# A change to a kernel

A Trainium2 kernel in raw Bass. Each change is traced through the code before it is run; then its result is given, and at the end why.

## The inputs

The reference program's inputs, by name, type and shape:

~~~text
x: float32 [8, 1024, 64]
adj: float32 [8, 1024, 1024]
nodemask: bool [8, 1024]
L0_gnn_W1: float32 [64, 128]
L0_gnn_b1: float32 [128]
L0_gnn_W2: float32 [128, 64]
L0_gnn_b2: float32 [64]
~~~

## The kernel

This version passes the check below. Parts that the changes do not touch are left out, as marked.

~~~python
import concourse.bass as bass
from concourse import mybir
from contextlib import ExitStack
FP32 = mybir.dt.float32
FP16 = mybir.dt.float16
BF16 = mybir.dt.bfloat16
I32 = mybir.dt.int32
ALU = mybir.AluOpType
ACT = mybir.ActivationFunctionType
AX = mybir.AxisListType
NETWORKS = {
    3: [(0, 2), (0, 1), (1, 2)],
    4: [(0, 2), (1, 3), (0, 1), (2, 3), (1, 2)],
    5: [(0, 3), (1, 4), (0, 2), (1, 3), (0, 1), (2, 4), (1, 2), (3, 4), (2, 3)],
# ... lines 15 to 20 stand in the diff
         (3, 12), (13, 14), (4, 8), (7, 11), (1, 2), (1, 4), (7, 13), (2, 8), (11, 14), (2, 4), (5, 6),
         (9, 10), (11, 13), (3, 8), (7, 12), (6, 8), (10, 12), (3, 5), (7, 9), (3, 4), (5, 6), (7, 8),
# ... lines 23 to 26 left out
def network_steps(slots, spares):
    wanted = set(range(top_rank(slots) + 1))
    kept = []
    wires = min(n for n in NETWORKS if n >= slots)
# ... lines 31 to 35 left out
    at = list(range(slots))
    free = list(range(slots, slots + spares))
# ... lines 38 to 55 left out
def quantile_gnn(nc, x, adj, nodemask, W1, b1, W2, b2, out):
    B, N, C = x.shape
    H = W1.shape[1]
    P = 128
    T = N // P
    NT = B * T
    BIG = 1e30
    LIST, SHORT = 16, 8
    FOLD = 4
# ... lines 65 to 67 left out
    PAIRS = T // 2
# ... lines 69 to 71 left out
    TOPS = 16
    RANKS = 12
    CH = 1
    NRING = 4
    NSIGN = 12
    NY = 2
    NB = 4
    UP = 4096.0
# ... lines 80 to 86 stand in the diff
             ("list", 6), ("list", 7), ("sort", 2), ("sort", 3)]
    group_of = {b: (g, i) for g, bs in enumerate(GROUPS) for i, b in enumerate(bs)}
# ... lines 89 to 96 stand in the diff
        at = HALF * (g % 2)
        for k in range(NK):
            slots, spares, n = class_shape(g, k)
            size = (slots + 1 + spares) * n * C
            need = max([i + 1 for i, (a, z) in enumerate(taken_parts) if a < at + size and at < z], default=0)
# ... lines 102 to 109 stand in the diff
        col, fill = 0, 0
        for k in range(NK):
# ... lines 112 to 114 left out
            fill, col = fill + n, col + n
            assert fill <= T
            if k in CUTS[g]:
                n_chunk, fill = n_chunk + 1, 0
# ... lines 119 to 125 stand in the diff
        if kind == "list":
# ... lines 127 to 129 left out
    uses.append(("finish", GROUPS[-1][0]))
    use_of = {u: i for i, u in enumerate(uses)}
# ... lines 132 to 138 stand in the diff
    ctx = ExitStack()
    with ctx:
        def sb(name, shape, dt):
            return ctx.enter_context(nc.sbuf_tensor(name, shape, dt))
        def sem(name):
            return ctx.enter_context(nc.semaphore(name))
# ... lines 145 to 148 left out
        arena = sb("arena", [P, ARENA], FP32)
        top_hot = sb("top_hot", [P, FOLD, T, P], FP16)
# ... lines 151 to 160 stand in the diff
        h1_sb = sb("h1_sb", [H, 2, HALF_N], FP32)
        yb = sb("yb", [P, NY, T, C], FP32)
        xr = sb("xr", [P, NY, T, C], FP32)
        acc = sb("acc", [P, NT], FP32)
        accc = sb("accc", [P, T], FP32)
        dcol = sb("dcol", [P, T, DEG], FP16)
# ... lines 167 to 172 stand in the diff
        ent_bit = sb("ent_bit", [P, FOLD, T, SHORT], I32)
        cand = sb("cand", [P, T, FOLD, SHORT], FP32)
# ... lines 175 to 180 left out
        top_list = sb("top_list", [P, 4, LIST], FP32)
        top_tmp = sb("top_tmp", [P, LIST], FP32)
# ... lines 183 to 189 stand in the diff
        ksum = sb("ksum", [P, T], FP32)
        keep = sb("keep", [P, T, 3, SHORT], FP32)
        kept = sb("kept", [P, T, SHORT], FP32)
        lists = sb("lists", [P, T, LIST], FP32)
# ... lines 194 to 196 left out
        flags = sb("flags", [P, B, 4, T], FP32)
# ... lines 198 to 201 left out
        scale = sb("scale", [P, NT], FP32)
        shift = sb("shift", [P, NT], FP32)
        ident = sb("ident", [P, P], FP32)
# ... lines 205 to 207 left out
        ones_h = sb("ones_h", [P, P], FP16)
# ... lines 209 to 222 stand in the diff
        b2s = sb("b2s", [1, HT * C], FP32)
# ... lines 224 to 226 left out
        padrow = sb("padrow", [1, C], FP32)
        root = sb("root", [P, 1], FP32)
        ps = ctx.enter_context(nc.psum_tensor("ps", [P, 8, 512], FP32))
        fold_ps = ps[:, 0:2, :].rearrange("p a (s n) -> p a s n", n=NF)
        moved_ps = ps[:, 2:4, 0:4 * RW].rearrange("p a (r w) -> p a r w", w=RW)
        pos_ps = ps[:, 2, 4 * RW:4 * RW + T * DEG].rearrange("p (t k) -> p t k", t=T)
        all_ps = ps[:, (PAIRS + 1) % 2, 0:3 * TOPS].rearrange("p (a k) -> p a k", a=3)
# ... lines 234 to 244 left out
        g_at = 3 * T * N // 2
        g_ones = arena[:, g_at:g_at + N // 2].bitcast(BF16)
        g_flip = arena[:, g_at + N // 2:g_at + N].bitcast(BF16)
# ... lines 248 to 256 stand in the diff
        oT_ps = h1_ps[0:C, :]
        y_ps = ps[:, 6, :].rearrange("p (t c) -> p t c", t=T)
        def wires(g, k):
            slots, spares, n = class_shape(g, k)
            a = places[g, k][0]
            return arena[:, a:a + (slots + 1 + spares) * n * C].rearrange(
                "p (s t c) -> p s t c", s=slots + 1 + spares, t=n)
# ... lines 264 to 267 left out
        pad_out = [sem(f"pad_out{b}") for b in range(B)]
        pool_step = sem("pool_step")
        consts_made = sem("consts_made")
# ... lines 271 to 275 left out
        folded = sem("folded")
# ... lines 277 to 286 left out
        spread_ready = sem("spread_ready")
        idx_ready = sem("idx_ready")
# ... lines 289 to 291 left out
        weights_ready = sem("weights_ready")
# ... lines 293 to 300 left out
        table_stored = [sem(f"table_stored{b}") for b in range(B)]
        rows_stored = sem("rows_stored")
        gathered = {(g, k): sem(f"gathered{g}_{k}") for g in range(len(GROUPS)) for k in range(NK)}
        sorted_ready = sem("sorted_ready")
        weighed = sem("weighed")
# ... lines 306 to 311 stand in the diff
        hidden = sem("hidden")
# ... lines 313 to 346 left out
        g_fin_ready = sem("g_fin_ready")
# ... lines 348 to 354 stand in the diff
            return top_rank(CLASSES[k][2] + 1) + 1
# ... lines 356 to 359 left out
        def half_no(b, half):
            return 2 * finish_order.index(b) + half
# ... lines 362 to 370 stand in the diff
            if use == 0:
                return
            kind, b = uses[use - 1]
# ... lines 374 to 386 left out
        def _(sp):
            sp.dma_start(xh[:, 0:T, :], x_t[:, 0:T, :]).then_inc(x_in, 16)
            def load_adj(c):
                if c >= NRING:
                    sp.wait_ge(signed, (c - NRING + 1) * CH)
# ... lines 392 to 395 left out
            sp.dma_start(mask8[:, :], nodemask.rearrange("b (t p) -> (b t) p", p=P)).then_inc(small_in, 16)
            sp.dma_start(w1s[0:C, :], W1).then_inc(small_in, 16)
            sp.dma_start(w1s[C:2 * C, :], W1).then_inc(small_in, 16)
            sp.dma_start(b1s[:, :], b1.rearrange("(h a) -> h a", a=1)).then_inc(small_in, 16)
            sp.dma_start(w2s[:, :], W2).then_inc(small_in, 16)
            for i in range(HT):
                sp.dma_start(b2s[:, i * C:(i + 1) * C], b2.rearrange("(a c) -> a c", a=1)).then_inc(small_in, 16)
            sp.wait_ge(pads_made, 1)
            def reload_x(b):
                n = finish_order.index(b)
                if n >= NY:
                    sp.wait_ge(fin_ready, n - NY + 1)
                sp.dma_start(xr[:, n % NY, :, :], x_t[:, b * T:(b + 1) * T, :]).then_inc(xr_in[n % NY], 16)
            def store(b):
                n = finish_order.index(b)
                sp.wait_ge(fin_ready, n + 1)
                sp.dma_start(out_t[:, b * T:(b + 1) * T, :], yb[:, n % NY, :, :]).then_inc(out_done[n % NY], 16)
            def store_half(b, half):
                n = finish_order.index(b)
                cut = slice(half * HT, (half + 1) * HT)
                sp.wait_ge(fin_ready, half_no(b, half) - halves_before_group(LATE) + finish_order.index(GROUPS[LATE][0]) + 1)
                sp.dma_start(out_t[:, b * T + half * HT:b * T + (half + 1) * HT, :],
                             yb[:, n % NY, cut, :]).then_inc(out_done[n % NY], 16)
            for c in range(NRING, NT // CH):
                if c == T // CH + NRING:
                    sp.wait_ge(x_in, 16)
                    sp.dma_start(xh[:, T:NT, :], x_t[:, T:NT, :]).then_inc(x_in, 16)
                if c == (NT - T // 2) // CH:
                    for b in GROUPS[0]:
                        reload_x(b)
                    for b in GROUPS[0]:
                        store(b)
# ... lines 428 to 434 stand in the diff
                for b in bs:
# ... lines 436 to 441 left out
            with sp.If(general_taken(sp) > 0):
                sp.wait_ge(all_stored, 1)
                with sp.Fori(0, B) as b:
                    sp.dma_start(g_h, h_rows_t[:, bass.ds(b * T, T), :]).then_inc(g_h_in, 16)
                    sp.dma_start(g_x, x_t[:, bass.ds(b * T, T), :]).then_inc(g_h_in, 16)
                    for i in range(T):
                        sp.wait_ge(g_adj_used, b * T + i + 1)
                        sp.dma_start(g_adj, adj_t[:, bass.ds(b * T + i, 1), :].rearrange(
                            "p t n -> p (t n)")).then_inc(g_adj_in, 16)
                    sp.wait_ge(g_hT_out, b + 1)
                    sp.dma_start(h_turned[bass.ds(b, 1), :, :].rearrange("b c n -> c (b n)"),
                                 g_oT).then_inc(g_hT_stored, 16)
                    sp.wait_ge(g_hT_stored, 16 * (b + 1))
                    sp.sem_inc(g_passed, 1)
                    with sp.Fori(0, C) as c:
                        sp.wait_ge(g_chan_done, b * C + c + 1)
                        sp.dma_start(g_row, h_turned[bass.ds(b, 1), bass.ds(c, 1), :].rearrange(
                            "b c n -> (b c) n").partition_broadcast(P)).then_inc(g_row_in, 16)
                    sp.wait_ge(g_fin_ready, b + 1)
                    sp.dma_start(out_t[:, bass.ds(b * T, T), :], g_fin).then_inc(g_out_done, 16)
                    sp.wait_ge(g_out_done, 16 * (b + 1))
                    sp.sem_inc(g_passed, 1)
        @block.gpsimd
        def _(pool):
            pool.memset(eyes[:, :, :], 0.0).then_inc(pool_step, 1)
            pool.memset(key_rows[:, :, :], 0.0).then_inc(pool_step, 1)
# ... lines 468 to 483 stand in the diff
            pool.affine_select(out=tri[:, :], in_=tri[:, :], compare_op=ALU.is_ge, fill=0.0, base=0,
                               pattern=[[-1, P]], channel_multiplier=1).then_inc(consts_made, 1)
# ... lines 486 to 492 left out
            pool.affine_select(out=ident[:, :], in_=ident[:, :], compare_op=ALU.not_equal, fill=1.0, base=0,
# ... lines 494 to 501 stand in the diff
                pool.memset(taushare[:, q:q + 1], tau * share)
# ... lines 503 to 536 stand in the diff
            tally = {}
            def note(ins, s=None):
                s = dve_step if s is None else s
                tally[id(s)] = tally.get(id(s), 0) + 1
                ins.then_inc(s, 1)
                return s, tally[id(s)]
            def step(ins, s=None):
                dve.wait_ge(*note(ins, s))
            def over(ap, shape):
                return ap.unsqueeze(2).to_broadcast(shape)
# ... lines 547 to 575 left out
            def top_entries(b, i):
                u = unit_no(b, i)
                dve.wait_ge(folded, u + 1)
# ... lines 579 to 604 left out
            def list_rows(b, hot_made):
                s = b % 2
                cut = slice(b * T, (b + 1) * T)
                dve.wait_ge(*hot_made)
# ... lines 609 to 614 stand in the diff
                    hot = make_hot(use, t, posd[:, t:t + 1])
                dve.wait_ge(*hot)
# ... lines 617 to 639 left out
            def list_top(b):
                u = unit_no(b, PAIRS)
                fold = fold_ps[:, u % 2, 0, :]
                dve.wait_ge(folded, u + 1)
# ... lines 644 to 660 left out
                skip, two = place[:, 1:2], place[:, 2:3]
                step(nc.vector.tensor_scalar(skip, m, 11.0, 6.0, ALU.is_ge, ALU.mult))
# ... lines 663 to 681 stand in the diff
                removed = all_ps[:, 1:3, :].rearrange("p a k -> p (a k)").unsqueeze(1).to_broadcast(full)
                step(nc.vector.tensor_tensor(hit[:, :, :], over(own, full), removed, ALU.is_equal))
# ... lines 684 to 697 left out
                note(nc.vector.tensor_reduce(kept[:, :, :], keep[:, :, :, :].rearrange("p t a e -> p t e a"),
                                             axis=AX.X, op=ALU.min))
# ... lines 700 to 705 left out
                step(nc.vector.tensor_tensor(lists[:, 1:T, 0:SHORT], kept[:, 1:T, :], srec[:, b, 1:T, 0:SHORT],
                                             ALU.mult))
                if b >= NB:
# ... lines 709 to 715 stand in the diff
                step(nc.vector.tensor_reduce(count[:, :], present[:, :, :], axis=AX.X, op=ALU.add))
                step(nc.vector.tensor_tensor(pos3[:, :, :], over(count[:, :], [P, T, 3]),
                                             taushare[:, :].unsqueeze(1).to_broadcast([P, T, 3]), ALU.mult))
                shape = [P, T, 3, RANKS]
                note(nc.vector.tensor_tensor(dist[:, :, :, :], kshare[:, :, :].unsqueeze(1).to_broadcast(shape),
                                             pos3[:, :, :].unsqueeze(3).to_broadcast(shape), ALU.subtract), dist_ready)
            def weights(b):
# ... lines 723 to 731 stand in the diff
                dve.wait_ge(self_in, GROUPS[g][-1] + 1)
                layers, _ = network_steps(slots + 1, spares)
                last = None
# ... lines 735 to 742 stand in the diff
                    for sa, sb_, mn, mx in layer:
                        if mn is not None:
                            mins.append(note(nc.vector.tensor_tensor(G[:, mn, :, :], G[:, sa, :, :], G[:, sb_, :, :],
                                                                     ALU.min)))
                            last = mins[-1]
                        else:
                            mins.append(None)
                    for j, (sa, sb_, mn, mx) in enumerate(layer):
                        if mx is not None:
                            if mins[j]:
                                dve.wait_ge(*mins[j])
                            last = note(nc.vector.tensor_tensor(G[:, mx, :, :], G[:, sa, :, :], G[:, sb_, :, :],
                                                                ALU.max), sorted_ready if (depth, j) == ends else None)
                assert (depth, j) == ends or not any(mx is not None for *_, mx in layers[-1])
            def back_order(b):
                use = use_of["finish", b]
                hot_user_done(dve, use)
                for t in range(T):
                    make_hot(use, t, srec[:, b, t, R_OWN:R_OWN + 1])
            def late_order(b):
                dve.wait_ge(folded, unit_no(B - 1, PAIRS + 1) + 1)
# ... lines 764 to 781 left out
            def finish(b):
                at = finish_order.index(b) % NY
                dve.wait_ge(y_out, half_no(b, 1) + 1)
                dve.wait_ge(xr_in[at], 16 * (finish_order.index(b) // NY + 1))
                note(nc.vector.tensor_tensor(yb[:, at, :, :], yb[:, at, :, :], xr[:, at, :, :], ALU.add), fin_ready)
# ... lines 787 to 888 left out
            note(nc.vector.memset(root[:, :], 1.0), below_made)
# ... lines 890 to 896 stand in the diff
            scale_and_shift(0)
            dve.wait_ge(consts_made, CONSTS)
            unweighted, coded = [], {}
            for n, (kind, i) in enumerate(STEPS):
# ... lines 901 to 915 left out
                back = GROUPS[i - 1] if i >= 1 else []
                if i == LATE:
                    dve.wait_ge(flag_sum, 1)
                    note(nc.vector.tensor_scalar(taken[:, :], flag_ps, 0.0, None, ALU.is_gt), flag_ready)
# ... lines 920 to 938 stand in the diff
                    finish_half(b, half)
# ... lines 940 to 942 left out
        def _(act):
            def sign(t):
                c = t // CH
                act.wait_ge(adj_in[c % NRING], 16 * (c // NRING + 1))
                if t >= NSIGN:
                    act.wait_ge(folded, unit_no((t - NSIGN) // T, PAIRS) + 1)
# ... lines 949 to 958 left out
            def normalise(b):
                cut = slice(b * T, (b + 1) * T)
                act.wait_ge(shift_ready, b + 1)
                for i in range(T):
                    t = b * T + i
# ... lines 964 to 970 stand in the diff
                if b >= 2:
                    act.wait_ge(rec_moved, b - 1)
                act.activation(recm[:, b % 2, :, R_H:RW], xh[:, b * T:(b + 1) * T, :], ACT.Copy,
                               scale=UP).then_inc(high_ready, 1)
            def mid_part(b):
# ... lines 976 to 978 left out
                act.activation(h_low[:, b % 2, :, 0, :], res[:, :, :], ACT.Copy).then_inc(mid_ready, 1)
            def sorted_records(b):
                act.wait_ge(rec_moved, b + 1)
                act.activation(srec[:, b, :, :].rearrange("p (a r) w -> p a r w", a=2),
                               moved_ps[:, :, :, 0:R_H], ACT.Copy).then_inc(srec_in, 1)
# ... lines 984 to 1001 stand in the diff
                    last = act.activation(tent[:, :, q, :], dist[:, :, q, :], ACT.Relu, bias=share3[:, q:q + 1],
                                          scale=-1.0)
                last.then_inc(tents_ready, 1)
            def weigh(g, k):
                r0, nt, slots, spares = CLASSES[k]
# ... lines 1007 to 1016 stand in the diff
                    last.then_inc(weighed, 1)
            def split_sums(g, k):
                c, fill, _, ends = chunks[g, k]
# ... lines 1020 to 1026 left out
                bank = ps[:, 4 + c % 2, 0:(z - a) * C].rearrange("p (t c) -> p t c", c=C)
                act.wait_ge(summed, class_no(g, k) + 1)
                for part in range(3):
                    if part:
# ... lines 1031 to 1036 stand in the diff
                    act.wait_ge(hidden, j - 1)
                act.activation(o_sb[:, j % 2, :], bank, ACT.Copy).then_inc(turned_out, 1)
# ... lines 1039 to 1112 left out
        def _(pe):
# ... lines 1114 to 1172 left out
            def tell_all(b):
# ... lines 1174 to 1180 stand in the diff
                n = class_shape(g, k)[2]
                bank = ps[:, 4 + c % 2, 0:(fill + n) * C].rearrange("p (t c) -> p t c", c=C)
                _, where = network_steps(slots + 1, spares)
                G = wires(g, k)
                if first and c >= 2:
                    pe.wait_ge(part_out, 3 * (c - 1))
# ... lines 1187 to 1191 left out
                if ends:
                    z = columns[g, k] + n
                    for part in range(2):
                        pe.wait_ge(part_out, 3 * c + part + 1)
                        nc.tensor.matmul(bank, minus[:, :], parts[:, z - fill - n:z, part * C:(part + 1) * C],
                                         start=False, stop=part == 1, skip_group_check=True).then_inc(part_less, 1)
            def turn(bank, hot, b, half, tiles, first, ends):
                cols = slice(half * HALF_N, (half + 1) * HALF_N)
                for n, (r, col) in enumerate(tiles):
                    nc.tensor.matmul(bank, parts[:, col, 0:2 * C], hot[:, r, cols],
                                     start=first and n == 0, stop=False, skip_group_check=True)
                if first:
                    for i in range(HT):
                        nc.tensor.matmul(bank[0:C, i * P:(i + 1) * P], xh[:, b * T + half * HT + i, :], ident[:, :],
                                         start=False, stop=False, skip_group_check=True)
                for n, (r, col) in enumerate(tiles):
                    last = nc.tensor.matmul(bank[0:C, :], parts[:, col, 2 * C:3 * C], hot[:, r, cols],
                                            start=False, stop=ends and n == len(tiles) - 1, skip_group_check=True)
                if ends:
                    last.then_inc(turned, 1)
            def hide(j):
# ... lines 1213 to 1222 left out
            def whole_batch(b):
                g, i = group_of[b]
                tiles = [at for k in range(NK) for at in tiles_of(g, k, i)]
# ... lines 1226 to 1231 stand in the diff
                    turn(ps[:, 6 + j % 2, :], onehot, b, half, tiles, True, True)
# ... lines 1233 to 1235 left out
                    to_y(j, ps[:, 6 + j % 2, :])
# ... lines 1237 to 1242 stand in the diff
                    i = group_of[b][1]
                    if i == 0:
                        hot = onehot
                        pe.wait_ge(hot_ready, T * (use_of["finish", b] + 1))
                    else:
                        hot = signs
# ... lines 1249 to 1264 left out
            pe.wait_ge(consts_made, FOLD_CONSTS)
            ahead = {}
            for n, (kind, i) in enumerate(STEPS):
                if kind == "list":
# ... lines 1269 to 1271 left out
                    if i == 0:
                        pe.wait_ge(consts_made, CONSTS)
# ... lines 1274 to 1380 left out
~~~

## The check

Each version is built for the chip and then run in the instruction-level simulator with its race detector on. The run must end, and the outputs must be finite and agree with the reference within bounds. A version can fail by a data race, a semaphore race, a deadlock, NaN or inf, wrong values, a read of memory that it has not written, or a refusal by the build. The simulator fills memory that was never written with NaN and refuses most reads of bytes that still belong to an earlier tile.

## Change 1, to the kernel above

~~~diff
--- before.py
+++ after.py
@@ -15,6 +15,8 @@
     6: [(0, 5), (1, 3), (2, 4), (1, 2), (3, 4), (0, 3), (2, 5), (0, 1), (2, 3), (4, 5), (1, 2), (3, 4)],
     8: [(0, 2), (1, 3), (4, 6), (5, 7), (0, 4), (1, 5), (2, 6), (3, 7), (0, 1), (2, 3), (4, 5), (6, 7),
         (2, 4), (3, 5), (1, 4), (3, 6), (1, 2), (3, 4), (5, 6)],
+    9: [(0, 3), (1, 7), (2, 5), (4, 8), (0, 7), (2, 4), (3, 8), (5, 6), (0, 2), (1, 3), (4, 5), (7, 8), (1, 4), (3, 6),
+        (5, 7), (0, 1), (2, 4), (3, 5), (6, 8), (2, 3), (4, 5), (6, 7), (1, 2), (3, 4), (5, 6)],
     16: [(0, 1), (2, 3), (4, 5), (6, 7), (8, 9), (10, 11), (12, 13), (14, 15), (0, 2), (1, 3), (4, 6), (5, 7),
          (8, 10), (9, 11), (12, 14), (13, 15), (0, 4), (1, 5), (2, 6), (3, 7), (8, 12), (9, 13), (10, 14),
          (11, 15), (0, 8), (1, 9), (2, 10), (3, 11), (4, 12), (5, 13), (6, 14), (7, 15), (5, 10), (6, 9),
@@ -80,7 +82,8 @@
     TAUS = [(0.25, 0.25), (0.5, 0.5), (0.75, 0.25)]
     R_OWN, R_DEG, R_MASK, R_H = SHORT, SHORT + 1, SHORT + 2, SHORT + 3
     RW = R_H + C
-    CLASSES = [(0, 1, 14, 3), (1, 1, 7, 2), (2, 2, 5, 2), (5, 2, 3, 2), (4, 1, 4, 2), (7, 1, 2, 1)]
+    CLASSES = [(0, 1, 14, 3), (0, 1, 8, 3), (1, 1, 7, 2), (2, 2, 5, 2), (5, 2, 3, 2), (4, 1, 4, 2), (7, 1, 2, 1)]
+    LOW, HIGH = 0, 1
     NK = len(CLASSES)
     GROUPS = [[0, 1], [2, 3], [4, 5], [6, 7]]
     STEPS = [("list", 0), ("list", 1), ("list", 2), ("list", 3), ("sort", 0), ("list", 4), ("list", 5), ("sort", 1),
@@ -89,8 +92,19 @@
     finish_order = [b for bs in GROUPS for b in bs]
     def class_shape(g, k):
         r0, nt, slots, spares = CLASSES[k]
-        return slots, spares, nt * len(GROUPS[g])
-    HALF = max(sum((slots + 1 + spares) * nt for _, nt, slots, spares in CLASSES) * len(bs) for bs in GROUPS) * C
+        return slots, spares, 1 if k in (LOW, HIGH) else nt * len(GROUPS[g])
+    def rows_of(i, k):
+        a = 64 * ((i + k) % 2)
+        return slice(a, a + 64)
+    def pieces(k, i):
+        r0, nt, _, _ = CLASSES[k]
+        if k in (LOW, HIGH):
+            return [(0, 0, rows_of(i, k))]
+        return [(r0 + t, t * 2 + i, slice(0, P)) for t in range(nt)]
+    def top_rows(b):
+        a = 64 * group_of[b][1]
+        return slice(a, a + TOPS)
+    HALF = sum((slots + 1 + spares) * n for slots, spares, n in (class_shape(0, k) for k in range(NK))) * C
     ARENA = 2 * HALF
     places, taken_parts = {}, []
     for g in range(len(GROUPS)):
@@ -102,8 +116,8 @@
             places[g, k] = (at, need)
             taken_parts.append((at, at + size))
             at += size
-    CUTS = {g: (2, 5) for g in range(len(GROUPS))}
-    CUTS[len(GROUPS) - 1] = (1, 2, 3, 4, 5)
+    CUTS = {g: (3, 6) for g in range(len(GROUPS))}
+    CUTS[len(GROUPS) - 1] = (2, 3, 4, 5, 6)
     chunks, columns = {}, {}
     n_chunk = 0
     for g in range(len(GROUPS)):
@@ -119,7 +133,7 @@
         assert fill == 0
     chunks_through = {g: max(chunks[g, k][0] for k in range(NK)) + 1 for g in range(len(GROUPS))}
     LATE = len(GROUPS) - 1
-    CODED = 3
+    CODED = 4
     GC = T * max(len(bs) for bs in GROUPS)
     uses = []
     for kind, i in STEPS:
@@ -132,7 +146,12 @@
     x_t = x.rearrange("b (t p) c -> p (b t) c", p=P)
     out_t = out.rearrange("b (t p) c -> p (b t) c", p=P)
     adj_t = adj.rearrange("b (t p) j -> p (b t) j", p=P)
-    tables = [nc.dram_tensor(f"table{b}", [N + 1, C], FP32, kind="Internal").ap() for b in range(B)]
+    tables = [nc.dram_tensor(f"table{g}", [2 * (N + 1), C], FP32, kind="Internal").ap() for g in range(len(GROUPS))]
+    def table_row(b, row):
+        return group_of[b][1] * (N + 1) + row
+    def table_of(b, row, n):
+        a = table_row(b, row)
+        return tables[group_of[b][0]][a:a + n, :]
     h_rows = nc.dram_tensor("h_rows", [B * N, C], FP32, kind="Internal").ap()
     h_rows_t = h_rows.rearrange("(t p) c -> p t c", p=P)
     h_turned = nc.dram_tensor("h_turned", [B, C, N], FP32, kind="Internal").ap()
@@ -151,10 +170,12 @@
         recm = sb("recm", [P, 2, T, RW], FP16)
         h_low = sb("h_low", [P, 2, T, 2, C], BF16)
         res = sb("res", [P, T, C], FP32)
-        parts = sb("parts", [P, GC, 3 * C], BF16)
+        parts = sb("parts", [P, GC + 2, 3 * C], BF16)
         srec = sb("srec", [P, B, T, R_H], FP32)
         nidx = sb("nidx", [P, NB, T, LIST], I32)
+        ntop = sb("ntop", [P, 2, 2, LIST], I32)
         wgt = sb("wgt", [P, NB, T, RANKS], FP32)
+        wtop = sb("wtop", [P, 2, 2, RANKS], FP32)
         dist = sb("dist", [P, T, 3, RANKS], FP32)
         tent = sb("tent", [P, T, 3, RANKS], FP32)
         o_sb = sb("o_sb", [P, 2, HALF_N], FP32)
@@ -167,6 +188,7 @@
         less = sb("less", [P, T, DEG], FP16)
         ptmp = sb("ptmp", [P, T, DEG], FP32)
         posd = sb("posd", [P, T], FP32)
+        swap = sb("swap", [P, 2, T], FP32)
         ent = sb("ent", [P, T, SHORT], FP32)
         ent_int = sb("ent_int", [P, T, SHORT], I32)
         ent_key = sb("ent_key", [P, T, SHORT], I32)
@@ -183,7 +205,7 @@
         gone = sb("gone", [P, 2, LIST], FP32)
         place = sb("place", [P, 4], FP32)
         remv = sb("remv", [P, 3], FP32)
-        spread = sb("spread", [TOPS, 3, TOPS], FP32)
+        spread = sb("spread", [P, 3, TOPS], FP32)
         hit = sb("hit", [P, T, 2 * TOPS], FP32)
         kill = sb("kill", [P, T, 3], FP32)
         kmax = sb("kmax", [P, T], FP32)
@@ -209,14 +231,14 @@
         key_rows = sb("key_rows", [2, 2, NF], FP16)
         descend = sb("descend", [P, N], FP16)
         codes = sb("codes", [P, DEG], FP32)
-        caps = sb("caps", [P, T], FP32)
+        caps = sb("caps", [P, 2, T], FP32)
         kk = sb("kk", [P, LIST], FP32)
         kshare = sb("kshare", [P, 3, RANKS], FP32)
         taushare = sb("taushare", [P, 3], FP32)
         share3 = sb("share3", [P, 3], FP32)
-        beyond = sb("beyond", [P, 1], FP32)
+        beyond = sb("beyond", [P, 2], FP32)
         below = sb("below", [P, 1], FP32)
-        ones_f = sb("ones_f", [TOPS, P], FP32)
+        ones_f = sb("ones_f", [P, P], FP32)
         w1s = sb("w1s", [2 * C, H], FP32)
         b1s = sb("b1s", [H, 1], FP32)
         w2s = sb("w2s", [H, C], FP32)
@@ -248,9 +270,10 @@
         g_ident = arena[:, g_at + N:g_at + N + P // 2].bitcast(BF16)
         g_off = arena[:, g_at + N + P // 2:g_at + N + P].bitcast(BF16)
         g_small = arena[:, g_at + N + P:g_at + N + P + 512]
-        g_rest = arena[:, g_at + N + P + 512:g_at + N + P + 512 + 5 * T * C].rearrange(
-            "p (a t c) -> p a t c", a=5, t=T)
-        g_h, g_agg, g_fin, g_fin2, g_x = [g_rest[:, i, :, :] for i in range(5)]
+        g_rest = arena[:, g_at + N + P + 512:g_at + N + P + 512 + 4 * T * C].rearrange(
+            "p (a t c) -> p a t c", a=4, t=T)
+        g_h, g_agg, g_fin, g_fin2 = [g_rest[:, i, :, :] for i in range(4)]
+        g_x = xr[:, 0, :, :]
         flip_ps = ps[:, 0, :].bitcast(BF16)
         count_ps = [ps[:, 2 * i:2 * i + 2, :].rearrange("p a n -> p (a n)") for i in range(2)]
         h1_ps = ps[:, 4:6, :].rearrange("p a n -> p (a n)")
@@ -306,6 +329,7 @@
         summed = sem("summed")
         part_out = sem("part_out")
         part_less = sem("part_less")
+        put_together = sem("put_together")
         turned = sem("turned")
         late_hot_ready = sem("late_hot_ready")
         turned_out = sem("turned_out")
@@ -348,7 +372,7 @@
         g_out_done = sem("g_out_done")
         g_passed = sem("g_passed")
         SMALL = 16 * (5 + HT)
-        FOLD_CONSTS, CONSTS = FOLD + 1, FOLD + 6
+        FOLD_CONSTS, CONSTS = FOLD + 1, FOLD + 5
         def class_no(g, k):
             return g * NK + k
         def ranks_of(k):
@@ -362,9 +386,9 @@
         def halves_before_group(g):
             return 2 * sum(len(GROUPS[j]) for j in range(g))
         def tiles_of(g, k, i):
-            r0, nt, _, _ = CLASSES[k]
-            nb = len(GROUPS[g])
-            return [(r0 + t, columns[g, k] + t * nb + i) for t in range(nt)]
+            if k in (LOW, HIGH):
+                return [(0, GC + i)] if k == LOW else []
+            return [(r, columns[g, k] + col) for r, col, _ in pieces(k, i)]
         def stores_before(n):
             return 16 * (n // NY)
         def hot_user_done(eng, use):
@@ -428,7 +452,7 @@
                 load_adj(c)
                 if c >= T // CH and c % 2 == 0 and c // 2 - T // 2 < B:
                     b = c // 2 - T // 2
-                    sp.dma_start(tables[b][N:N + 1, :], padrow[:, :]).then_inc(pad_out[b], 16)
+                    sp.dma_start(table_of(b, N, 1), padrow[:, :]).then_inc(pad_out[b], 16)
             for bs in GROUPS[1:-1]:
                 for b in bs:
                     reload_x(b)
@@ -468,16 +492,15 @@
             pool.memset(tri[:, :], 1.0).then_inc(pool_step, 1)
             pool.memset(ident[:, :], 0.0).then_inc(pool_step, 1)
             pool.memset(minus[:, :], 0.0).then_inc(pool_step, 1)
-            pool.memset(beyond[:, :], 1.0).then_inc(pool_step, 1)
             pool.memset(ones_h[:, :], 1.0)
-            pool.wait_ge(pool_step, 6)
+            pool.wait_ge(pool_step, 5)
             for q in range(FOLD):
                 pool.affine_select(out=eyes[:, q, :], in_=eyes[:, q, :], compare_op=ALU.not_equal,
                                    fill=float(512 << q), base=0, pattern=[[-1, P]],
                                    channel_multiplier=1).then_inc(consts_made, 1)
             pool.iota(key_rows[0:1, :, :], [[0, 2], [-1, NF]], base=NF, channel_multiplier=0,
                       allow_small_or_imprecise_dtypes=True).then_inc(pool_step, 1)
-            pool.wait_ge(pool_step, 7)
+            pool.wait_ge(pool_step, 6)
             pool.affine_select(out=key_rows[:, :, :], in_=key_rows[:, :, :], compare_op=ALU.is_equal,
                                fill=float(512 * ((1 << FOLD) - 1)), base=0, pattern=[[0, 2], [0, NF]],
                                channel_multiplier=1).then_inc(consts_made, 1)
@@ -494,8 +517,6 @@
                                pattern=[[-1, P]], channel_multiplier=1).then_inc(consts_made, 1)
             pool.affine_select(out=minus[:, :], in_=minus[:, :], compare_op=ALU.not_equal, fill=-1.0, base=0,
                                pattern=[[-1, P]], channel_multiplier=1).then_inc(consts_made, 1)
-            pool.affine_select(out=beyond[:, :], in_=beyond[:, :], compare_op=ALU.is_ge, fill=0.0, base=-TOPS,
-                               pattern=[[0, 1]], channel_multiplier=1).then_inc(consts_made, 1)
             pool.iota(kk[:, :], [[1, LIST]], base=1, channel_multiplier=0,
                       allow_small_or_imprecise_dtypes=True)
             for q, (tau, share) in enumerate(TAUS):
@@ -503,34 +524,41 @@
                 pool.memset(share3[:, q:q + 1], share)
                 pool.iota(kshare[:, q, :], [[1, RANKS]], base=0, channel_multiplier=0,
                           allow_small_or_imprecise_dtypes=True).then_inc(pool_step, 1)
-            pool.wait_ge(pool_step, 10)
+            pool.wait_ge(pool_step, 9)
             for q, (tau, share) in enumerate(TAUS):
                 pool.tensor_scalar(kshare[:, q, :], kshare[:, q, :], share, None, ALU.mult)
-            for r0, nt, slots, _ in CLASSES:
-                cap = LIST if r0 == 0 else slots
-                pool.memset(caps[:, r0:r0 + nt], float(2 * cap - N))
             pool.memset(ones_f[:, :], 1.0).then_inc(consts_made, 1)
             def gather(g, k, i):
                 r0, nt, slots, _ = CLASSES[k]
-                b = GROUPS[g][i]
-                for r in range(nt):
+                for t in range(1 if i is None else nt):
                     for s in range(slots):
+                        if i is None:
+                            to, idx = wires(g, k)[:, s, 0, :], ntop[:, g % 2, k, s:s + 1]
+                        else:
+                            to, idx = wires(g, k)[:, s, 2 * t + i, :], nidx[:, GROUPS[g][i] % NB, r0 + t, s:s + 1]
+                        last = N if i == 0 else 2 * N + 1
                         pool.indirect_dma_start(
-                            out=wires(g, k)[:, s, r * len(GROUPS[g]) + i, :], out_offset=None,
-                            in_=tables[b][:, :],
-                            in_offset=bass.IndirectOffsetOnAxis(ap=nidx[:, b % NB, r0 + r, s:s + 1], axis=0),
-                            bounds_check=N, oob_is_err=False).then_inc(gathered[g, k], 16)
+                            out=to, out_offset=None, in_=tables[g][0:last + 1, :],
+                            in_offset=bass.IndirectOffsetOnAxis(ap=idx, axis=0),
+                            bounds_check=last, oob_is_err=False).then_inc(gathered[g, k], 16)
             for g, bs in enumerate(GROUPS):
-                turns = [(k, i) for i in range(len(bs)) for k in range(NK)]
+                whole = [k for k in range(NK) if k not in (LOW, HIGH)]
+                turns = [(LOW, None), (HIGH, None)]
                 if g:
-                    turns.sort()
-                for n, (k, i) in enumerate(turns):
-                    if i == 0 and places[g, k][1]:
+                    turns += [(k, i) for k in whole for i in range(2)]
+                else:
+                    turns = [(k, 0) for k in whole] + turns + [(k, 1) for k in whole]
+                free, there = set(), set()
+                for k, i in turns:
+                    if places[g, k][1] and k not in free:
                         pool.wait_ge(summed, places[g, k][1])
-                    if n == [j for _, j in turns].index(i):
-                        pool.wait_ge(idx_ready, bs[i] + 1)
-                        pool.wait_ge(table_stored[bs[i]], 16)
-                        pool.wait_ge(pad_out[bs[i]], 16)
+                    free.add(k)
+                    for b in bs if i is None else [bs[i]]:
+                        if b not in there:
+                            pool.wait_ge(idx_ready, 3 * (b + 1))
+                            pool.wait_ge(table_stored[b], 16)
+                            pool.wait_ge(pad_out[b], 16)
+                        there.add(b)
                     gather(g, k, i)
         @block.vector
         def _(dve):
@@ -609,6 +637,12 @@
                 dve.wait_ge(counted, b + 1)
                 step(nc.vector.tensor_tensor(ptmp[:, :, :], dcol[:, :, :], pos_ps, ALU.mult))
                 step(nc.vector.tensor_reduce(posd[:, :], ptmp[:, :, :], axis=AX.X, op=ALU.add))
+                if group_of[b][1]:
+                    note(nc.vector.tensor_scalar(swap[:, 0, :], posd[:, :], float(N - P + 1), 64.0, ALU.is_ge, ALU.mult))
+                    step(nc.vector.tensor_scalar(swap[:, 1, :], posd[:, :], float(N - P // 2 + 1), 128.0,
+                                                 ALU.is_ge, ALU.mult))
+                    step(nc.vector.tensor_tensor(swap[:, 0, :], swap[:, 0, :], swap[:, 1, :], ALU.subtract))
+                    step(nc.vector.tensor_tensor(posd[:, :], posd[:, :], swap[:, 0, :], ALU.add))
                 use = use_of["list", b]
                 hot_user_done(dve, use)
                 for t in range(T):
@@ -663,19 +697,21 @@
                 step(nc.vector.scalar_tensor_tensor(skip, m, 13.0, skip, ALU.is_ge, ALU.add))
                 step(nc.vector.scalar_tensor_tensor(skip, m, 15.0, skip, ALU.is_ge, ALU.add))
                 step(nc.vector.tensor_tensor(skip, skip, srec[:, b, 0, R_MASK:R_MASK + 1], ALU.mult))
-                note(nc.vector.tensor_tensor(flags[:, b, 3, 1:2], skip, beyond[:, :], ALU.mult))
+                note(nc.vector.tensor_tensor(flags[:, b, 3, 1:2], skip, beyond[:, group_of[b][1]:group_of[b][1] + 1], ALU.mult))
                 step(nc.vector.tensor_scalar(two, skip, 2.0, None, ALU.mult))
                 note(nc.vector.scalar_tensor_tensor(gone[:, 0, :], kk[:, :], skip, L0, ALU.is_equal, ALU.mult))
                 note(nc.vector.tensor_scalar(remv[:, 0:1], own, 2048.0, None, ALU.add))
                 step(nc.vector.scalar_tensor_tensor(gone[:, 1, :], kk[:, :], two, L0, ALU.is_equal, ALU.mult))
                 step(nc.vector.tensor_reduce(remv[:, 1:3], gone[:, :, :], axis=AX.X, op=ALU.add))
-                note(nc.vector.tensor_tensor(spread[:, :, :], ident[0:TOPS, 0:TOPS].unsqueeze(1).to_broadcast(
-                    [TOPS, 3, TOPS]), over(remv[0:TOPS, :], [TOPS, 3, TOPS]), ALU.mult), spread_ready)
+                tops = top_rows(b)
+                note(nc.vector.tensor_tensor(spread[tops, :, :], ident[tops, tops].unsqueeze(1).to_broadcast(
+                    [TOPS, 3, TOPS]), over(remv[tops, :], [TOPS, 3, TOPS]), ALU.mult), spread_ready)
                 step(nc.vector.tensor_tensor(top_list[:, 1, :], L0, gone[:, 0, :], ALU.subtract))
                 step(nc.vector.tensor_tensor(top_list[:, 2, :], top_list[:, 1, :], gone[:, 1, :], ALU.subtract))
             def list_sorted(b):
                 own = srec[:, b, :, R_OWN]
-                note(nc.vector.tensor_tensor(flags[:, b, 0, :], srec[:, b, :, R_DEG], caps[:, :], ALU.subtract))
+                note(nc.vector.tensor_tensor(flags[:, b, 0, :], srec[:, b, :, R_DEG], caps[:, group_of[b][1], :],
+                                             ALU.subtract))
                 note(nc.vector.tensor_copy(kill[:, :, 0], own))
                 dve.wait_ge(folded, unit_no(b, PAIRS + 1) + 1)
                 full = [P, T, 2 * TOPS]
@@ -709,7 +745,13 @@
                     old_g, _ = group_of[b - NB]
                     for k in range(NK):
                         dve.wait_ge(gathered[old_g, k], 16 * CLASSES[k][2] * class_shape(old_g, k)[2])
-                note(nc.vector.tensor_scalar(nidx[:, b % NB, :, :], lists[:, :, :], -1.0, float(N), ALU.mult, ALU.add),
+                g, i = group_of[b]
+                fill = float(table_row(b, N))
+                for k in (LOW, HIGH):
+                    rows = rows_of(i, k)
+                    note(nc.vector.tensor_scalar(ntop[rows, g % 2, k, :], lists[rows, 0, :], -1.0, fill,
+                                                 ALU.mult, ALU.add), idx_ready)
+                note(nc.vector.tensor_scalar(nidx[:, b % NB, :, :], lists[:, :, :], -1.0, fill, ALU.mult, ALU.add),
                      idx_ready)
                 note(nc.vector.tensor_copy(flags[:, b, 3, 0:1], lists[:, 0, CLASSES[0][2]:CLASSES[0][2] + 1]))
                 step(nc.vector.tensor_scalar(present[:, :, :], lists[:, :, :], 0.0, None, ALU.is_gt))
@@ -723,9 +765,14 @@
                 dve.wait_ge(tents_ready, b + 1)
                 if b >= NB:
                     dve.wait_ge(weighed, ranks_before(group_of[b - NB][0] + 1, 0))
+                g, i = group_of[b]
+                for k in (LOW, HIGH):
+                    rows = rows_of(i, k)
+                    note(nc.vector.tensor_reduce(wtop[rows, g % 2, k, :], tent[rows, 0, :, :].rearrange("p q k -> p k q"),
+                                                 axis=AX.X, op=ALU.add), weights_ready)
                 note(nc.vector.tensor_reduce(wgt[:, b % NB, :, :], tent[:, :, :, :].rearrange("p t q k -> p t k q"),
                                              axis=AX.X, op=ALU.add), weights_ready)
-            def sort_class(g, k, between=None, at=None):
+            def sort_class(g, k):
                 slots, spares, n = class_shape(g, k)
                 G = wires(g, k)
                 dve.wait_ge(gathered[g, k], 16 * slots * n)
@@ -735,8 +782,6 @@
                 ends = [(i, j) for i, layer in enumerate(layers) for j, (_, _, _, mx) in enumerate(layer)
                         if mx is not None][-1]
                 for depth, layer in enumerate(layers):
-                    if depth == at:
-                        between()
                     if last:
                         dve.wait_ge(*last)
                     mins = []
@@ -890,7 +935,16 @@
             note(nc.vector.memset(padrow[:, :], BIG), pads_made)
             note(nc.vector.memset(lists[:, :, :], 0.0))
             note(nc.vector.memset(below[:, :], -1.17549435e-38), below_made)
+            note(nc.vector.memset(beyond[:, :], 1.0))
+            for k, (r0, nt, slots, _) in enumerate(CLASSES):
+                cap = LIST if k == LOW else slots
+                for i in range(2):
+                    rows = rows_of(i, k) if k in (LOW, HIGH) else slice(0, P)
+                    note(nc.vector.memset(caps[rows, i, r0:r0 + nt], float(2 * cap - N)))
             step(nc.vector.memset(flags[:, :, :, :], 0.0))
+            for i in range(2):
+                rows = top_rows(GROUPS[0][i])
+                step(nc.vector.memset(beyond[rows, i:i + 1], 0.0))
             statistics(0)
             dve.wait_ge(small_in, SMALL)
             note(nc.vector.tensor_copy(maskr[:, :], mask8[:, :]), mask_float)
@@ -920,19 +974,17 @@
                 for k in range(NK):
                     if k == CODED and n + 1 < len(STEPS) and STEPS[n + 1][0] == "list":
                         coded[STEPS[n + 1][1]] = code_degrees(STEPS[n + 1][1])
-                    if k == 0 and back:
-                        back_order(back[0])
-                        sort_class(i, k, lambda: back_order(back[1]), 9)
-                    else:
-                        sort_class(i, k)
+                    if k < len(back):
+                        back_order(back[k])
+                    sort_class(i, k)
                     for b in unweighted:
                         weights(b)
                     unweighted = []
-                    if k < len(back):
-                        finish(back[k])
-                    if i == LATE and k == 0:
+                    if 1 <= k <= len(back):
+                        finish(back[k - 1])
+                    if i == LATE and k == 1:
                         late_order(GROUPS[LATE][1])
-                    if i == LATE and k == 1:
+                    if i == LATE and k == 2:
                         back_order(GROUPS[LATE][0])
             for b in GROUPS[LATE]:
                 for half in range(2):
@@ -964,7 +1016,7 @@
                     act.activation(xh[:, t, :], xh[:, t, :], ACT.Relu, bias=shift[:, t:t + 1],
                                    scale=scale[:, t:t + 1]).then_inc(h_ready, 1)
                 act.wait_ge(h_ready, (b + 1) * T)
-                act.dma_start(tables[b][0:N, :].rearrange("(t p) c -> p t c", p=P),
+                act.dma_start(table_of(b, 0, N).rearrange("(t p) c -> p t c", p=P),
                               xh[:, cut, :]).then_inc(table_stored[b], 16)
                 act.dma_start(h_rows_t[:, cut, :], xh[:, cut, :]).then_inc(rows_stored, 16)
             def high_part(b):
@@ -984,18 +1036,22 @@
             def own_values(b):
                 act.wait_ge(self_moved, b + 1)
                 g, i = group_of[b]
-                nb = len(GROUPS[g])
                 for k, (r0, nt, slots, _) in enumerate(CLASSES):
                     if places[g, k][1]:
                         act.wait_ge(summed, places[g, k][1])
-                    to = wires(g, k)[:, slots, :, :].rearrange("p (r b) c -> p r b c", b=nb)
+                    if k in (LOW, HIGH):
+                        rows = rows_of(i, k)
+                        last = act.activation(wires(g, k)[rows, slots, 0, :], moved_ps[rows, 0, 0, R_H:RW], ACT.Copy,
+                                              scale=1.0 / UP)
+                        continue
+                    to = wires(g, k)[:, slots, :, :].rearrange("p (r b) c -> p r b c", b=2)
                     last = act.activation(to[:, :, i, :], moved_ps[:, r0 // 4, r0 % 4:r0 % 4 + nt, R_H:RW], ACT.Copy,
                                           scale=1.0 / UP)
                 last.then_inc(self_in, 1)
             def tents(b):
                 act.wait_ge(dist_ready, b + 1)
                 if b >= 1:
-                    act.wait_ge(weights_ready, b)
+                    act.wait_ge(weights_ready, 3 * b)
                 act.activation(dist[:, :, :, :], dist[:, :, :, :], ACT.Abs).then_inc(tent_step, 1)
                 act.wait_ge(tent_step, b + 1)
                 for q in range(3):
@@ -1007,10 +1063,13 @@
                 bs = GROUPS[g]
                 _, where = network_steps(slots + 1, spares)
                 G = wires(g, k)
-                act.wait_ge(weights_ready, bs[-1] + 1)
+                act.wait_ge(weights_ready, 3 * (bs[-1] + 1))
                 act.wait_ge(sorted_ready, class_no(g, k) + 1)
                 for r in range(ranks_of(k)):
-                    for t in range(nt):
+                    if k in (LOW, HIGH):
+                        col = G[:, where[r], 0, :]
+                        last = act.activation(col, col, ACT.Copy, scale=wtop[:, g % 2, k, r:r + 1])
+                    for t in range(0 if k in (LOW, HIGH) else nt):
                         for i, b in enumerate(bs):
                             col = G[:, where[r], t * len(bs) + i, :]
                             last = act.activation(col, col, ACT.Copy, scale=wgt[:, b % NB, r0 + t, r:r + 1])
@@ -1031,6 +1090,13 @@
                         act.wait_ge(part_less, 2 * c + part)
                     act.activation(parts[:, a:z, part * C:(part + 1) * C], bank,
                                    ACT.Copy).then_inc(part_out, 1)
+                if chunks[g, LOW][0] == c:
+                    act.wait_ge(part_out, 3 * (c + 1))
+                    for i in range(2):
+                        for j in (LOW, HIGH):
+                            rows = rows_of(i, j)
+                            act.activation(parts[rows, GC + i, :], parts[rows, columns[g, j], :],
+                                           ACT.Copy).then_inc(put_together, 1)
             def turned_half(j, bank):
                 act.wait_ge(turned, j + 1)
                 if j >= 2:
@@ -1174,7 +1240,7 @@
                 pe.wait_ge(consts_made, CONSTS)
                 pe.wait_ge(spread_ready, b + 1)
                 pe.wait_ge(fold_free, unit_no(b, PAIRS + 1) - 1)
-                nc.tensor.matmul(all_ps, ones_f[:, :], spread[:, :, :], start=True, stop=True).then_inc(folded, 1)
+                nc.tensor.matmul(all_ps, ones_f[top_rows(b), :], spread[top_rows(b), :, :], start=True, stop=True).then_inc(folded, 1)
             def sum_class(g, k):
                 r0, nt, slots, spares = CLASSES[k]
                 c, fill, first, ends = chunks[g, k]
@@ -1226,6 +1292,7 @@
                 js = [half_no(b, 0), half_no(b, 1)]
                 pe.wait_ge(hot_ready, T * (use_of["finish", b] + 1))
                 pe.wait_ge(part_out, 3 * chunks_through[g])
+                pe.wait_ge(put_together, 4 * (g + 1))
                 for half, j in enumerate(js):
                     if j >= 2:
                         pe.wait_ge(y_out, j - 1)
@@ -1237,6 +1304,7 @@
             def turn_late(k, half_list):
                 c = chunks[LATE, k][0]
                 pe.wait_ge(part_out, 3 * (c + 1))
+                pe.wait_ge(put_together, 4 * (LATE + 1))
                 pe.wait_ge(flag_ready, 1)
                 ks = [j for j in range(NK) if chunks[LATE, j][0] == c]
                 for b, half in half_list:
~~~

### Trace

**Step 1. Hunks in order.**
- `NETWORKS[9]` is new. `CLASSES` gains `(0, 1, 8, 3)`, so NK is 7. LOW/HIGH have n = 1, and `rows_of`, `pieces`, `top_rows`, HALF, CUTS, CODED and `tables` change.
- `parts` gains two columns. `ntop`, `wtop`, `swap` are new. `spread`, `ones_f`, `caps`, `beyond` change shape. `g_x` moves to `xr[:, 0]`.
- Semaphores: `put_together` is new, CONSTS is FOLD+5, `pool_step` counts fall by one, and `idx_ready` and `weights_ready` give three per batch.
- Pool: `beyond` and `caps` leave, and the gather loop is rewritten.
- Vector: `posd` swap, `spread[tops]`, `ntop`, `wtop`, new constants, `back_order`/`finish` moved by class.
- ACT: `own_values`, `weigh`, `split_sums`. PE: `ones_f[top_rows(b), :]` and two `put_together` waits.

**Step 2. Network and layout.** The 9-wire list has 4+4+4+3+4+3+3 = 25 comparators in seven layers, with no wire used twice in a layer. It is the known 9-input network. HIGH has 8+1 = 9 wires and so picks it. The body of `network_steps` is left out; `sort_class` asserts the ending condition, and the last layer `(1, 2), (3, 4), (5, 6)` has maxima of wanted ranks.

With T = 8, C = 64, N = 1024, HALF/C is 18+12+20+32+24+14+8 = 128, against 134 before. ARENA is 16384 words. `g_at` = 12288, and `g_rest` starts at 13952 and ends at 16000, inside. SBUF falls by 3072 bytes in the arena and grows by 768+256+192+64+32+4 = 1316, a net fall.

**Step 3. Chunks.** Column counts by class are 1, 1, 2, 4, 4, 2, 2. CUTS (3, 6) give 8 and 8, meeting `assert fill <= T` and `assert fill == 0`. The late group gives 4, 4, 4, 2, 2. Columns total 16 = GC, so GC and GC+1 are free for the joined tiles.

**Step 4. Pool constants.** The remaining `pool_step` memsets are eyes, key_rows, tri, ident, minus = 5. The iota makes 6, and three kshare iotas make 9. One `consts_made` increment left with `beyond`, so FOLD+5 agrees. Does Vector write `caps` and `beyond` before use? The `caps` memsets and the full `beyond` memset are notes; `step(memset(flags))` waits for their count. The zeroing of rows 0:16 in column 0 and 64:80 in column 1 follows that wait, so it cannot be overtaken. `caps` column 0 is written in both 64-row halves for each i; the other r0 ranges cover 1 to 7.

**Step 5. The swap.** For i = 1, `posd` in 897..960 gets +64 and `posd` from 961 gets 64−128 = −64. That exchanges the two halves of the top tile and nothing else. Both products are covered by the following `step`, and the add follows another `step`. The 64 highest-degree rows, batch 1, sit in partitions 64..127, which is `rows_of(1, LOW)`. Batch 0 uses 0..63. The heaviest 16 sit at 64:80, matching `top_rows`.

**Step 6. The top-list broadcast.** `ident[tops, tops]` for 64:80 is a 16×16 identity block, and it and `remv[tops, :]` start in the same quadrant. The matmul reads `ones_f[64:80]` and `spread[64:80]`, both starting at 64, a legal row-tile start as the Trainium skill's TensorE page states. The output stays 128×48 in one bank. `ones_f` now has 128 rows, all set by Pool before the last `consts_made`. The `fold_free` wait remains.

**Step 7. Indices and tables.** Batch i = 1 starts at row 1025; its fill is 2049, the pad row. `fill − list` lands in 1025..2049, and in 0..1024 for i = 0. LOW's `ntop` column has batch 0 in rows 0..63 and batch 1 in 64..127, HIGH the reverse, so all 128 offsets are written. The pad and data writes use `table_of` at disjoint rows.

Could a gather race with the other batch's store? For g = 0 the first turns are `(k, 0)`, which view only rows 0..1024. LOW then waits `idx_ready` 6, `table_stored[1]` and `pad_out[1]` before viewing 2050 rows. For g ≥ 1 LOW comes first and waits for both batches. No overlap is unordered.

**Step 8. Counts and reuse.** LOW issues 14 gathers = 224, equal to 16·14·1. HIGH gives 128. Class 3 issues 2·2·5 = 20 = 5·4. `ntop[g % 2]` is rewritten by group g+2 after the `b >= NB` loop waits on every `gathered[old_g, k]`, LOW and HIGH included. `wtop[g % 2]` is rewritten after `weighed` covers all of group g−2. `tents` waits 3·b, the third increment being the `wgt` reduction; `weigh` waits 3·(bs[-1]+1). Any wait on these in left-out lines cannot be seen.

**Step 9. Own values and weights.** ACT writes slot 14 (LOW) and 8 (HIGH) by halves, so after both batches each column is full. `self_in` is attached to the last class, and the sort waits for the group's second batch. `wtop` halves match the same rows. No row of either column stays NaN.

**Step 10. Joining the tiles.** `split_sums` waits its own `part_out` 3·(c+1), then makes four copies per group: LOW and HIGH rows of batch i into GC+i. `put_together` 4·(g+1) is waited in `whole_batch` and `turn_late` before the matmuls read GC+i. `tiles_of` gives HIGH an empty list, so tile 0 is counted once.

Can group g+1 overwrite GC+i while PE reads group g? The copies follow the writes of the columns of LOW's chunk in `split_sums`, which need the same release. The guard there is in left-out lines; it would have to cover all of group g's turns, since those read columns 0..7 of both batches in the last matmuls too.

**Step 11. Order on Vector.** Now: `back_order(back[0])`, sort LOW, `weights`, `back_order(back[1])`, sort HIGH, `finish(back[0])`, sort class 2, `finish(back[1])`. Use order on the one-hot is unchanged. The second `back_order` needs PE to have turned `back[0]`, whose one-hot was issued earlier. Sort LOW depends on gathers and `self_in`. `weights` now precedes the second `back_order`, so ACT must not hold `tents` behind `back[1]`; ACT's main order is left out and the printed lines show no cycle. The late hooks move from k = 0, 1 to 1, 2, matching the first late chunk ending at k = 2.

**Step 12. General path.** `g_x` in `xr[:, 0]` is loaded after `all_stored`, and reloads wait `g_out_done` of the previous trip. Its 512 words fit.

**Step 13. Forecast.** No printed line yields a fault. The riskiest new access is the PE read of `parts[:, GC + i]`, closed by `pe.wait_ge(put_together, 4 * (g + 1))`. The residual risk is the unseen ACT and PE order and the unseen release of `parts`. A pass is expected.

Verdict before the run: it passes the check (chance of passing: 77 in 100).

### Result

The version passed the check. It also gave the right result on a Trainium2 chip.

## Why change 1 passed

A near version failed with a data race:

~~~text
PsumBankConflict: PSUM bank conflict (core 0): PE WRITE(ps) and the earlier PE WRITE(ps) both use PSUM bank 6, partitions 0-31, and nothing orders them: the earlier instruction is PE instruction #1620 and engine PE is only synchronized with PE instructions through #1619. PSUM collision: two Tensor Engine matmuls from different row tiles (stationary operands at SBUF partitions 0 and 64, tiling mode 64x128) write the same PSUM bank quadrant (partitions 0-127 and 0-127) without ordering. The PE array runs different row tiles of one tiling mode concurrently; on trn2 this is NRT error 1004 (PSUM_COLLISION) at 4 or more fp32 columns per matmul and silently wrong sums at 1-2 columns.
[cut]
~~~

From that version to this one (the hunks that bear on the fault; 3 others are left out):

~~~diff
--- before.py
+++ after.py
@@ -171,5 +171,5 @@
         h_low = sb("h_low", [P, 2, T, 2, C], BF16)
         res = sb("res", [P, T, C], FP32)
-        parts = sb("parts", [P, GC, 3 * C], BF16)
+        parts = sb("parts", [P, GC + 2, 3 * C], BF16)
         srec = sb("srec", [P, B, T, R_H], FP32)
         nidx = sb("nidx", [P, NB, T, LIST], I32)
@@ -386,5 +387,7 @@
             return 2 * sum(len(GROUPS[j]) for j in range(g))
         def tiles_of(g, k, i):
-            return [(r, columns[g, k] + col, rows) for r, col, rows in pieces(k, i)]
+            if k in (LOW, HIGH):
+                return [(0, GC + i)] if k == LOW else []
+            return [(r, columns[g, k] + col) for r, col, _ in pieces(k, i)]
         def stores_before(n):
             return 16 * (n // NY)
@@ -1087,4 +1091,11 @@
                     act.activation(parts[:, a:z, part * C:(part + 1) * C], bank,
                                    ACT.Copy).then_inc(part_out, 1)
+                if chunks[g, LOW][0] == c:
+                    act.wait_ge(part_out, 3 * (c + 1))
+                    for i in range(2):
+                        for j in (LOW, HIGH):
+                            rows = rows_of(i, j)
+                            act.activation(parts[rows, GC + i, :], parts[rows, columns[g, j], :],
+                                           ACT.Copy).then_inc(put_together, 1)
             def turned_half(j, bank):
                 act.wait_ge(turned, j + 1)
@@ -1253,6 +1264,6 @@
             def turn(bank, hot, b, half, tiles, first, ends):
                 cols = slice(half * HALF_N, (half + 1) * HALF_N)
-                for n, (r, col, rows) in enumerate(tiles):
-                    nc.tensor.matmul(bank, parts[rows, col, 0:2 * C], hot[rows, r, cols],
+                for n, (r, col) in enumerate(tiles):
+                    nc.tensor.matmul(bank, parts[:, col, 0:2 * C], hot[:, r, cols],
                                      start=first and n == 0, stop=False, skip_group_check=True)
                 if first:
@@ -1260,6 +1271,6 @@
                         nc.tensor.matmul(bank[0:C, i * P:(i + 1) * P], xh[:, b * T + half * HT + i, :], ident[:, :],
                                          start=False, stop=False, skip_group_check=True)
-                for n, (r, col, rows) in enumerate(tiles):
-                    last = nc.tensor.matmul(bank[0:C, :], parts[rows, col, 2 * C:3 * C], hot[rows, r, cols],
+                for n, (r, col) in enumerate(tiles):
+                    last = nc.tensor.matmul(bank[0:C, :], parts[:, col, 2 * C:3 * C], hot[:, r, cols],
                                             start=False, stop=ends and n == len(tiles) - 1, skip_group_check=True)
                 if ends:
@@ -1282,4 +1293,5 @@
                 pe.wait_ge(hot_ready, T * (use_of["finish", b] + 1))
                 pe.wait_ge(part_out, 3 * chunks_through[g])
+                pe.wait_ge(put_together, 4 * (g + 1))
                 for half, j in enumerate(js):
                     if j >= 2:
~~~

The change splits node tile 0 of each group into LOW and HIGH columns whose 64-row halves belong to different batches. The easiest place to break is the turn on the PE, which must take one batch's half from each column.

The near version did it with row slices: `nc.tensor.matmul(bank, parts[rows, col, 0:2 * C], hot[rows, r, cols]`. For the split tiles the stationary operand then starts at partition 0 or 64, and both matmuls write the same bank. Its message says so: row tiles at partitions 0 and 64, mode 64x128, both writing bank 6 with nothing ordering them. The message and the Trainium skill's PSUM page give the rule: different row tiles of one tiling mode may not write one bank and quadrant at the same time, and PE program order does not prevent it.

This version has ACT copy the halves into one full column, `act.activation(parts[rows, GC + i, :], parts[rows, columns[g, j], :]`. `tiles_of` returns `[(0, GC + i)] if k == LOW else []`, and `turn` reads `parts[:, col, 0:2 * C]`. Every turn matmul therefore contracts 128 partitions and no row tile arises there. `pe.wait_ge(put_together, 4 * (g + 1))` orders the four copies before the read.

The trace in hindsight. The forecast was right. Step 10 carries it: the joined column, its four copies per group and the PE wait. It treats them only as a data hand-over and does not name the row-tile collision that the full-height read avoids. Step 6 accepts a row tile at partition 64 for `ones_f[top_rows(b), :]` as "a legal row-tile start" without asking which neighbouring PE matmul shares its bank; the run reports no conflict there. Step 2's 25 comparators and 128 slots, step 3's eight and eight columns and step 8's 224 and 128 recount correctly. The release of `parts` in step 10 and the ACT order in step 11 rested on left-out lines; the passing run shows no race or deadlock from them in the simulator. One detail of step 10 is false: the turns do not read columns 0 and 1 of `parts`, since `tiles_of` gives `GC + i` for LOW and nothing for HIGH. They read columns 2 to 15 and `GC + i`, so the release that step 10 asks for is still needed.

To carry over. When a change splits a matmul's contraction into partition halves, check whether matmuls from different row tiles of one tiling mode write the same PSUM bank and quadrant without ordering; issue order on the PE does not suffice.
